# A change to a kernel

A Trainium2 kernel in raw Bass. Each change is traced through the code before it is run; then its result is given, and at the end why.

## The inputs

From the reference program:

~~~python
kernel_name = 'mk_perceiver_d1_seqx_r8_099cb9'
~~~

The reference program's inputs, by name, type and shape:

~~~text
x: float32 [8, 32, 512]
ctx_4096: float32 [8, 512, 512]
L0_xattn_Wq: float32 [1536, 512]
L0_xattn_Wk: float32 [384, 512]
L0_xattn_Wv: float32 [384, 512]
L0_xattn_Wo: float32 [512, 1536]
L0_attn_wq_a: float32 [192, 512]
L0_attn_q_norm_w: float32 [192]
L0_attn_wq_b: float32 [6144, 192]
L0_attn_wkv_a: float32 [128, 512]
L0_attn_kv_norm_w: float32 [64]
L0_attn_wkv_b: float32 [8192, 64]
L0_attn_wo: float32 [512, 4096]
L0_ffn_weight: float16 [512, 512]
L0_ffn_bias: float16 [1, 512]
~~~

## The kernel

This version passes the check below. Parts that the changes do not touch are left out, as marked.

~~~python
from contextlib import ExitStack
import numpy as np
import concourse.bass as bass
from concourse import mybir
ALU = mybir.AluOpType
ACT = mybir.ActivationFunctionType
AX = mybir.AxisListType
F32 = mybir.dt.float32
F32R = mybir.dt.float32r
F16 = mybir.dt.float16
P = 128
B, S, D = 8, 32, 512
TOK = B * S
TT = TOK // P
KC = D // P
CTX = 512
H, KV, HD = 16, 4, 96
G = H // KV
KVD = KV * HD
KEYS = CTX + S
HALF = KEYS // 2
NK = KVD // P
NV = CTX // P
NU = NK + NV
OT = H * HD // P
OG = OT // KV
XSCALE = 1.0 / float(np.sqrt(np.float32(HD)))
NH, NOPE, ROPE, VD = 32, 128, 64, 128
QL, KL = 192, 64
QB = QL - P
LAT = QL + KL + ROPE
MSCALE = 1.0 / float(np.sqrt(np.float32(NOPE + ROPE)))
LN_EPS, RMS_EPS = 1e-5, 1e-6
PAIRS = (B - 4) // 2
WARM = 5
B_PROJ, B_S, B_LAT, B_PAIR = 0, 2, 4, 6
B_TURN, B_OUT = 6, 7
NPAIR = NH // 2
RC = NH // 2 * ROPE
NQUAD = NH // 4
HP = NPAIR // 2
PARTNER = [i ^ 16 for i in range(32)]
def is_first(b):
    return isinstance(b, int) and b == 0
def left(b):
    return B - 1 - b if isinstance(b, int) else B
def each_batch(engine, step):
    step(0, 0)
    with engine.Fori(0, PAIRS) as i:
        for u in (1, 2):
            step(2 * i + u, u % 2)
    for b in range(2 * PAIRS + 1, B):
        step(b, b % 2)
def blocks_of(j):
    out, r = [], 0
    while r < P:
        head, at = divmod(P * j + r, HD)
        n = min(HD - at, P - r)
        out.append((r, head, at, n))
        r += n
    return out
def bits(halves):
    return halves.bitcast(F32)
def build(nc, A, out):
    with ExitStack() as ctx:
        def sb(name, shape, dt=F32, scope=ctx):
            return scope.enter_context(nc.sbuf_tensor(name, shape, dt))
        def sem(name):
            return ctx.enter_context(nc.semaphore(name))
        def overlay(region, nbytes, *groups):
            made = []
            for group in groups:
                with ExitStack() as scope:
                    made.append([sb(n, s, d, scope) for n, s, d in group])
            sb(region, [P, nbytes // 4])
            return made
        ps = ctx.enter_context(nc.psum_tensor("ps", [P, 8, 512], F32))
# ... lines 78 to 119 left out
        (kt0, v0, xl), (oh, mraw0, gap0, wvn, wrh), (qlat,), (och,) = overlay(
            "r_kv", 32768,
            [("kt0", [HD, 2, KV, KEYS], F32R), ("v0", [P, NV + 1, KVD], F32), ("xl", [P, KC, TOK], F32R)],
            [("oh", [P, OT, TOK], F32R), ("mraw0", [P, 4, QL], F32), ("gap0", [P, 256], F32), ("wvn", [P, NH, KL], F32),
             ("wrh", [P, NH, ROPE], F32R)],
            [("qlat", [P, NPAIR, TOK], F32)],
# ... lines 126 to 138 left out
        (klat, kst, pr, pt), (wrs, woxh2, wa01), (wrs_, qpe), (wrs__, ocl) = overlay(
            "r_misc", 25088,
            [("klat", [HD, 2, KV, TOK], F32R), ("kst", [P, 2, NK, CTX], F32R),
             ("pr", [P, KEYS + S * (KV - 1)], F32), ("pt", [P, 512], F32)],
            [("wrs", [P, NH, ROPE], F32R), ("woxh2", [P, 4, D], F32R), ("wa01", [P, 2, LAT], F32)],
            [("wrs_", [P, NH, ROPE], F32R), ("qpe", [P, NPAIR, TOK], F32)],
# ... lines 145 to 159 left out
        rope_scratch = nc.dram_tensor("rope_scratch", [2, 3, P, RC], F32, kind="Internal").ap()
        vlat = nc.dram_tensor("vlat_scratch", [TOK, KVD], F32, kind="Internal").ap()
        QPARTS = H * HD // 512
# ... lines 163 to 198 left out
        s_biased = sem("s_biased")
        sides = (slice(0, D // 2), slice(D // 2, D))
        def side_bank(side):
            return B_S + 1 if side.start == 0 else B_LAT + 1
        s_absorbed, s_absorbed_high, s_absorbed_low = (
            sem(n) for n in ("s_absorbed", "s_absorbed_high", "s_absorbed_low"))
# ... lines 205 to 207 left out
        s_keyT, s_keyT_out, s_key_partner = sem("s_keyT"), sem("s_keyT_out"), sem("s_key_partner")
        s_queries, s_query_lat, s_rope_read = (
            sem(n) for n in ("s_queries", "s_query_lat", "s_rope_read"))
        s_mla_scores, s_mla_masked, s_mla_max, s_mla_shifted, s_mla_exps, s_mla_inverse, s_mla_probs, s_mla_probsT = (
            sem(n) for n in ("s_mla_scores", "s_mla_masked", "s_mla_max", "s_mla_shifted", "s_mla_exps",
                             "s_mla_inverse", "s_mla_probs", "s_mla_probsT"))
        s_weighted, s_weighted_high, s_weighted_low = (
            sem(n) for n in ("s_weighted", "s_weighted_high", "s_weighted_low"))
        s_combined, s_combined_high, s_combined_low = (
            sem(n) for n in ("s_combined", "s_combined_high", "s_combined_low"))
        s_wf_exact = sem("s_wf_exact")
        s_out = sem("s_out")
        mv = small[:, 0:4].rearrange("p (t c) -> p t c", t=TT)
        bns = small[:, 4:16].rearrange("p (t c) -> p t c", t=TT)
        va, sd, rr, nt = (small[:, 16 + 4 * i:20 + 4 * i] for i in range(4))
        nm, rs, ri = (small[:, 32 + 4 * i:36 + 4 * i] for i in range(3))
        ssq = small[:, 44:48]
        vb, sdb, rrb, ntb = (small[:, 188 + 4 * i:192 + 4 * i] for i in range(4))
        mmx = [small[:, 60 + 16 * w:76 + 16 * w] for w in range(4)]
        msum = [small[:, 124 + 16 * w:140 + 16 * w] for w in range(4)]
        block = ctx.enter_context(nc.Block())
        NPRO = NK + H * HD // P + TT
        QTILES = H * HD // P
        def cbank(p):
            if p < 6 or p == 8:
                return B_PAIR + p % 2
            return B_LAT + (p + (p > 8)) % 2
        def pbank(t):
            return B_PAIR + 1 - t
        def xbank(q):
            return 2 * (q % 2)
        def ybank(q):
            return 2 * (q % 2) + 1
        def of_batch(x, h, j):
            return x[:, HP * h:HP * h + HP, :].rearrange("p a (t j s) -> p j t a s", t=TT, j=4)[:, j]
        def kbank(b, par, j):
            return B_PROJ + (j if is_first(b) else (par + j) % 2)
        def sbank(g):
            return B_S + 2 * (g % 2)
        def latents_turned(g):
            return ps[:, sbank(g) + 1, HALF:HALF + P]
        def probs(g, first, last):
            return pr[:, S * g + first:S * g + last]
        def last_turned(i):
            return ps[:, (B_PROJ + 1, B_LAT)[i], 0:TOK].rearrange("p (k c) -> p k c", k=2)
        OPIECES = 1 + OG
        def vbank(b, par, i):
            return B_S + 1 if is_first(b) and i == 0 else B_PROJ + (par + NK + i) % 2
        KDMA, LKDMA = 16 * 6, 16 * 2
        @block.sync
        def _(sp):
            for k in range(KC):
                sp.dma_start(wst[:, 0, k, :], A["wkT"][:, k, :]).then_inc(s_wk[k], 16)
            sp.dma_start(wst[:, 1], A["wvT"]).then_inc(s_wv, 16)
            sp.dma_start(xs[:], A["x"].rearrange("(t p) d -> p t d", p=P)).then_inc(s_x, 16)
            for i in range(QPARTS):
                c = slice(512 * i, 512 * i + 512)
                sp.dma_start(wq[:, :, c], A["wqT"][:, :, c]).then_inc(s_wq[i], 16)
            def context(b):
                sp.wait_ge(s_ctx_low, KC * b)
                for k in range(KC):
                    sp.dma_start(raw[:, k, :], A["ctxT"][b][:, k, :]).then_inc(s_ctx[k], 16)
            def keys(b, par):
                for j in range(NK):
                    sp.wait_ge(s_k_out, NK * b + j + 1)
                    for r, g, at, n in blocks_of(j):
                        sp.dma_start(bits(kt[par][at:at + n, :, g, S:KEYS]),
                                     bits(kst[r:r + n, :, j, :])).then_inc(s_keys, 16)
            def latent_keys(b, par):
                for half in range(2):
                    sp.dma_start(bits(kt[par][:, half, :, 0:S]),
                                 bits(klat[:, half, :, bass.ds(S * b, S)])).then_inc(s_latent_keys[par], 16)
            def latent_values(b, par):
                for g in range(KV):
                    c = slice(HD * g, HD * g + HD)
                    sp.dma_start(vv[par][S * g:S * g + S, NV, c], vlat[bass.ds(S * b, S), c]
                                 ).then_inc(s_latent_values[par], 16)
# ... lines 285 to 305 left out
            def out_weights(n):
                sp.dma_start(woxr[n][:], A["woxT"][:, 4 * n:4 * n + 4, :]).then_inc(s_wox[n], 16)
            def rope_load(c):
                sp.dma_start(rope_raw[c][:], A["wqr"][c]).then_inc(s_rope_raw[c], 16)
            def rope_save(c):
                sp.wait_ge(s_rope_low, c + 1)
                sp.dma_start(rope_scratch[0, c], bits(rope_hi[c])).then_inc(s_rope_saved, 16)
                sp.dma_start(rope_scratch[1, c], bits(rope_lo[c][:])).then_inc(s_rope_saved, 16)
# ... lines 314 to 378 left out
        def _(pool):
            def low(b, par, k):
                pool.wait_ge(s_ctx_high, KC * b + k + 1)
                pool.tensor_tensor(hl[par][:, k, :], raw[:, k, :], hh[par][:, k, :],
                                   ALU.subtract).then_inc(s_ctx_low, 1)
            def queries(b, par):
                pool.tensor_copy(qc[par][:, 0], qT[:, :, bass.ds(b * S, S)]).then_inc(s_q_high, 1)
            pool.memset(kpT[:], 0.0).then_inc(s_zeroed, 1)
            pool.memset(v0[:, NV, :], 0.0).then_inc(s_zeroed, 1)
            for k in range(KC):
                pool.wait_ge(s_wv_high, k + 1)
                pool.tensor_tensor(wvl[:, k, :], wst[:, 1, k, :], wvh[:, k, :], ALU.subtract).then_inc(s_wv_split, 1)
            for m in range(QTILES):
                c = slice(P * (m % 4), P * (m % 4) + P)
                pool.wait_ge(s_wq_high, m + 1)
                pool.tensor_tensor(hl1[:, :, c], wq[:, :, P * m:P * m + P], hh1[:, :, c],
                                   ALU.subtract).then_inc(s_wq_low, 1)
            pool.wait_ge(s_wq_low, QTILES)
            pool.memset(v1[:, NV, :], 0.0).then_inc(s_zeroed, 1)
            pool.wait_ge(s_q_high, 1)
            queries(1, 1)
            def ahead_of(b, par):
                if left(b) >= 2:
                    for k in range(KC):
                        low(b + 2, par, k)
                    pool.wait_ge(s_scores, KV * (b + 1))
                    queries(b + 2, par)
            def rope_low(c):
                pool.wait_ge(s_rope_high, c + 1)
                pool.tensor_tensor(rope_lo[c][:], rope_raw[c][:], rope_hi[c], ALU.subtract).then_inc(s_rope_low, 1)
            def wox_low(first, last):
                for i in range(first, last):
                    pool.wait_ge(s_wox_high, i + 1)
                    n, at = i // 4, i % 4
                    pool.tensor_tensor(woxl[n][:, at, :], woxr[n][:, at, :], woxh[n][:, at, :],
                                       ALU.subtract).then_inc(s_wox_low, 1)
            def half_low(i):
                c = slice(OT // 2 * i, OT // 2 * i + OT // 2)
                pool.wait_ge(s_half_high, i + 1)
                pool.tensor_tensor(ol[:, c, 0:P], outT[:, c, 0:P], oh[:, c, 0:P], ALU.subtract
                                   ).then_inc(s_half_split, 1)
            def beside(b, par):
                ahead_of(b, par)
                if is_first(b):
                    rope_low(0)
                    rope_low(1)
                if left(b) == 2:
                    rope_low(2)
# ... lines 427 to 431 left out
            def stat(tile):
                return tile.unsqueeze(2).to_broadcast([P, 16, 32])
            def shift(u):
                sc = pm[:, u, :].rearrange("p (a t) -> p a t", a=16)
                pool.wait_ge(s_mla_max, u + 1)
                pool.tensor_tensor(sc, sc, stat(mmx[u]), ALU.subtract).then_inc(s_mla_shifted, 1)
            def norm(u):
                sc = pm[:, u, :].rearrange("p (a t) -> p a t", a=16)
                pool.wait_ge(s_mla_inverse, u + 1)
                pool.tensor_tensor(sc, sc, stat(msum[u]), ALU.mult).then_inc(s_mla_probs, 1)
# ... lines 442 to 452 left out
        def _(act):
            for k in range(KC):
                act.dma_start(raw[:, k, :], A["ctxT"][0][:, k, :]).then_inc(s_ctx[k], 16)
            for k in range(KC):
                act.wait_ge(s_ctx[k], 16)
                act.copy(hh0[:, k, :], raw[:, k, :]).then_inc(s_ctx_high, 1)
            act.dma_start(ident[:], A["ident"]).then_inc(s_const, 16)
            act.dma_start(ropek[:], A["ropek"]).then_inc(s_const, 16)
# ... lines 461 to 465 left out
            def root(n, lo, hi):
                act.wait_ge(s_var, n)
                act.activation(sd[:, lo:hi], va[:, lo:hi], ACT.Sqrt).then_inc(s_sd, 1)
            def rms_root(n, t):
                act.wait_ge(s_var, n)
                act.activation(sdb[:, 2 * t:2 * t + 2], vb[:, 2 * t:2 * t + 2], ACT.Sqrt).then_inc(s_sd, 1)
            def wox_high(first, last):
                for i in range(first, last):
                    n, at = i // 4, i % 4
                    if at == 0:
                        act.wait_ge(s_wox[n], 16)
                    if i == 4:
                        act.wait_ge(s_q_low, B)
                    if i == 8:
                        act.wait_ge(s_keys, KDMA * B)
                    act.copy(woxh[n][:, at, :], woxr[n][:, at, :]).then_inc(s_wox_high, 1)
            def half_high(i):
                if i == 0:
                    act.wait_ge(s_scores, KV * (B - 1))
                c = slice(OT // 2 * i, OT // 2 * i + OT // 2)
                act.copy(oh[:, c, 0:P], outT[:, c, 0:P]).then_inc(s_half_high, 1)
            def rope_high(c):
                act.wait_ge(s_rope_raw[c], 16)
                act.copy(rope_hi[c], rope_raw[c][:]).then_inc(s_rope_high, 1)
            def turn_out(n, bank, dst, first=0, last=TT):
                for t in range(first, last):
                    act.wait_ge(s_xn_turned, TT * n + t + 1)
                    act.copy(dst[:, :, P * t:P * t + P],
                             ps[:, bank + t, :].rearrange("p (k c) -> p k c", k=KC)).then_inc(s_xnT, 1)
            def v_out(b, par, i):
                n = NU * b + NK + i
                act.wait_ge(s_projected, n + 1)
                act.copy(vv[par][:, i, :], ps[:, vbank(b, par, i), 0:KVD]).then_inc(s_v_out, 1)
            for j in range(NK):
                act.wait_ge(s_projected, j + 1)
                act.copy(kst[:, 0, j, :], ps[:, kbank(0, 0, j), :]).then_inc(s_k_high, 1)
            root(1, 0, TT)
            for i in range(NV - 1):
# ... lines 504 to 506 left out
            for m in range(NPRO):
# ... lines 508 to 517 left out
                else:
                    act.copy(dst, src).then_inc(s_lat_out, 1)
                if NK <= m < NK + QTILES and (m - NK) % 2:
                    act.wait_ge(s_klat, 16 * 6)
# ... lines 522 to 524 left out
            def k_high(b, par, j):
                if j == 0:
                    act.wait_ge(s_keys, KDMA * b)
                act.wait_ge(s_projected, NU * b + j + 1)
                act.copy(kst[:, 0, j, :], ps[:, kbank(b, par, j), :]).then_inc(s_k_high, 1)
            def exps(n, g):
                act.wait_ge(s_negmax, n + 1)
                act.activation(probs(g, 0, KEYS).rearrange("p (a k) -> p a k", a=2), ps[:, sbank(g):sbank(g) + 2, 0:HALF], ACT.Exp,
                               bias=nm[:, g:g + 1], accum_out=rs[:, g:g + 1]).then_inc(s_exps, 1)
# ... lines 534 to 536 left out
            def softmax(b, par):
                first, more, ahead = is_first(b), left(b) >= 1, left(b) >= 2
                for g in range(KV):
# ... lines 540 to 551 left out
                    if not (first and g == 0):
                        act.wait_ge(s_attended, n)
                    act.copy(pt[:], ps[:, B_TURN, :]).then_inc(s_probsT, 1)
                    if more and g < 2:
                        v_out(b + 1, 1 - par, 2 * g)
# ... lines 557 to 572 left out
            def absorbed_high(m):
                bank = B_S if m % 2 == 0 else B_PAIR
                act.wait_ge(s_absorbed, m + 1)
                act.copy(wah[:, 8 * m:8 * m + 8, :],
                         ps[:, bank, :].rearrange("p (h c) -> p h c", h=8)).then_inc(s_absorbed_high, 1)
                act.copy(was[0:QB, 8 * m:8 * m + 8, :],
                         ps[0:QB, bank + 1, :].rearrange("p (h c) -> p h c", h=8)).then_inc(s_absorbed_high, 1)
            def latent_squares(t):
                act.wait_ge(s_latents, t + 1)
                act.activation(xn[:, t, 0:QL], ps[:, B_LAT + t, 0:QL], ACT.Square,
                               accum_out=ssq[:, 2 * t:2 * t + 1]).then_inc(s_squares, 1)
                act.activation(xn[:, t, QL:QL + KL], ps[:, B_LAT + t, QL:QL + KL], ACT.Square,
                               accum_out=ssq[:, 2 * t + 1:2 * t + 2]).then_inc(s_squares, 1)
            def absorb_out(m):
                act.wait_ge(s_absorb_raw, m + 1)
                bank = B_S if m % 2 == 0 else B_PAIR
                for i in range(2):
                    act.copy(mraw[m][:, 2 * i:2 * i + 2, :],
                             ps[:, bank + i, 0:2 * QL].rearrange("p (a q) -> p a q", a=2)).then_inc(s_absorb_out, 1)
            root(2, 0, 1)
            act.wait_ge(s_rope_saved, 96)
            turn_out(1, B_PROJ, xnT, 0, 1)
            absorb_out(0)
            root(3, 1, 2)
            absorb_out(1)
            latent_squares(0)
            turn_out(1, B_PROJ, xnT, 1, 2)
            rms_root(4, 0)
            absorbed_high(0)
            absorbed_high(1)
            latent_squares(1)
            rms_root(5, 1)
            absorb_out(2)
            absorb_out(3)
            act.wait_ge(s_latT, 1)
            act.copy(qlah[:], ps[:, B_PROJ, 0:TOK]).then_inc(s_latT_high, 1)
            act.copy(qlbh[:], ps[:, B_PROJ, TOK:2 * TOK]).then_inc(s_latT_high, 1)
            absorbed_high(2)
            def key_out():
                act.wait_ge(s_keyT, 1)
                act.copy(kpT[:, 0:2], ps[:, B_LAT, :].rearrange("p (a t) -> p a t", a=2)).then_inc(s_keyT_out, 1)
            def query_lat(q):
                act.wait_ge(s_queries, 2 * q + 2)
                act.copy(qlat[:, 2 * q:2 * q + 2, :],
                         ps[:, xbank(q), :].rearrange("p (i c) -> p i c", i=2)).then_inc(s_query_lat, 1)
            def latent_exps(w):
                act.wait_ge(s_mla_shifted, w + 1)
                act.activation(pm[:, w, :], pm[:, w, :], ACT.Exp, scale=MSCALE).then_inc(s_mla_exps, 1)
            def combined_high(p):
                act.wait_ge(s_combined, p + 1)
                act.copy(wc[p // 4][:, 2 * (p % 4), :], ps[:, cbank(p), :]).then_inc(s_combined_high, 1)
            def weighted_high(h):
                act.wait_ge(s_weighted, h + 1)
                for j in range(4):
                    act.copy(of_batch(och, h, j),
                             ps[:, j, :].rearrange("p (t a s) -> p t a s", t=TT, a=HP)).then_inc(s_weighted_high, 1)
            query_lat(0)
            absorbed_high(3)
            query_lat(1)
            key_out()
            query_lat(2)
            query_lat(3)
            query_lat(4)
            combined_high(0)
            combined_high(1)
            combined_high(2)
            combined_high(3)
            query_lat(5)
            latent_exps(0)
            query_lat(6)
            latent_exps(1)
            query_lat(7)
            combined_high(4)
            combined_high(5)
            weighted_high(0)
            combined_high(6)
            combined_high(7)
            combined_high(8)
            latent_exps(2)
            combined_high(9)
            latent_exps(3)
            for p in range(10, 13):
                combined_high(p)
            weighted_high(1)
            for p in range(13, NPAIR):
                combined_high(p)
            root(6, 0, 1)
            turn_out(2, B_PROJ, x3h, 0, 1)
            root(7, 1, 2)
            for i in range(2):
                act.wait_ge(s_xn_turned, 2 * TT + 2 + i)
                act.copy(x3h[:, 2 * i:2 * i + 2, P:TOK], last_turned(i)).then_inc(s_xnT, 1)
            act.wait_ge(s_residual, 2 * TT + 2)
            act.dma_start(out[P:TOK, sides[0]], xs[:, 1, sides[0]]).then_inc(s_out, 16)
        @block.vector
        def _(dve):
            chain = [0, 0]
            def link(ins):
                chain[0] += 1
                ins.then_inc(s_link, 1)
                dve.wait_ge(s_link, chain[0] + chain[1])
            def inverse_root(n, lo, hi, cols=(va, sd, rr, nt)):
                va, sd, rr, nt = (c[:, lo:hi] for c in cols)
                dve.wait_ge(s_sd, n)
                link(dve.reciprocal(rr, sd))
                if hi - lo == 1:
                    link(dve.scalar_tensor_tensor(out=nt, in0=va, scalar=rr, in1=rr, op0=ALU.mult, op1=ALU.mult))
                else:
                    link(dve.tensor_tensor(nt, rr, rr, ALU.mult))
                    link(dve.tensor_tensor(nt, nt, va, ALU.mult))
                link(dve.tensor_scalar(nt, nt, -0.5, 1.5, ALU.mult, ALU.add))
                link(dve.tensor_tensor(rr, rr, nt, ALU.mult))
            def stats(t):
                link(dve.bn_stats(bns[:, t, :], xs[:, t, :]))
                link(dve.bn_aggr(mv[:, t, :], bns[:, t, :]))
            def normalise(n, lo, hi):
                dve.tensor_scalar(va[:, lo:hi], mv[:, lo:hi, 1], LN_EPS, None, ALU.add).then_inc(s_var, 1)
                inverse_root(n, lo, hi)
                for t in range(lo, hi):
                    dve.tensor_scalar(xn[:, t, :], xs[:, t, :], mv[:, t, 0:1], rr[:, t:t + 1],
                                      ALU.subtract, ALU.mult).then_inc(s_xn, 1)
            def high(b, par, k):
                dve.wait_ge(s_ctx[k], 16 * (b + 1))
                dve.tensor_copy(hh[par][:, k, :], raw[:, k, :]).then_inc(s_ctx_high, 1)
            def turn_low(n, bank, hi, lo, first=0, last=TT):
                for t in range(first, last):
                    c = slice(P * t, P * t + P)
                    dve.wait_ge(s_xnT, TT * n + t + 1)
                    dve.tensor_tensor(lo[:, :, c], ps[:, bank + t, :].rearrange("p (k c) -> p k c", k=KC), hi[:, :, c],
                                      ALU.subtract).then_inc(s_xnT_low, 1)
            def k_low(b, par, j):
                dve.wait_ge(s_k_high, NK * b + j + 1)
                dve.tensor_tensor(kst[:, 1, j, :], ps[:, kbank(b, par, j), :], kst[:, 0, j, :], ALU.subtract
                                  ).then_inc(s_k_out, 1)
            for k in range(KC):
                dve.wait_ge(s_wk[k], 16)
                link(dve.tensor_copy(wkh[:, k, :], wst[:, 0, k, :]))
                dve.tensor_tensor(wkl[:, k, :], wst[:, 0, k, :], wkh[:, k, :], ALU.subtract).then_inc(s_wk_split, 1)
                dve.wait_ge(s_ctx_high, k + 1)
                dve.tensor_tensor(hl0[:, k, :], raw[:, k, :], hh0[:, k, :], ALU.subtract).then_inc(s_ctx_low, 1)
            dve.wait_ge(s_wv, 16)
            def wv_high(k):
                dve.tensor_copy(wvh[:, k, :], wst[:, 1, k, :]).then_inc(s_wv_high, 1)
# ... lines 716 to 723 left out
            def wq_high(m):
                if m >= 4:
                    dve.wait_ge(s_lat_units, NK + m - 3)
                if m % 4 == 0:
                    dve.wait_ge(s_wq[m // 4], 16)
                c = slice(P * (m % 4), P * (m % 4) + P)
                dve.tensor_copy(hh1[:, :, c], wq[:, :, P * m:P * m + P]).then_inc(s_wq_high, 1)
# ... lines 731 to 733 left out
            for m in range(NK):
                dve.wait_ge(s_lat_out, m + 1)
                dve.tensor_tensor(klst[:, 1, m, :], ps[:, B_LAT + m % 4, 0:TOK], klst[:, 0, m, :],
                                  ALU.subtract).then_inc(s_klst_low, 1)
            for m in range(4, QTILES):
                wq_high(m)
            dve.wait_ge(s_lat_units, NK + QTILES)
            for k in range(KC):
                high(1, 1, k)
                dve.wait_ge(s_ctx_high, KC + k + 1)
                dve.tensor_tensor(hl1[:, k, :], raw[:, k, :], hh1[:, k, :], ALU.subtract).then_inc(s_ctx_low, 1)
            dve.wait_ge(s_qT, 16 * 24)
            dve.tensor_copy(qc[0][:, 0], qT[:, :, 0:S]).then_inc(s_q_high, 1)
            def query_low(b, par):
                dve.wait_ge(s_q_high, b + 1)
                dve.tensor_tensor(qc[par][:, 1], qT[:, :, bass.ds(b * S, S)], qc[par][:, 0], ALU.subtract
                                  ).then_inc(s_q_low, 1)
            query_low(0, 0)
            query_low(1, 1)
            def o_out(b, first, last):
                n, c = last - first, bass.ds(S * b, S)
                o = ps[:, B_OUT, P * first:P * last].rearrange("p (g h s) -> p g h s", g=n, s=S)
                to = outT[:, OG * first:OG * last, c].rearrange("p (g h) s -> p g h s", g=n)
                dve.tensor_copy(to[0:HD], o[0:HD, :, 0:OG]).then_inc(s_placed, 1)
                for i in range(OG):
                    dve.tensor_copy(to[HD:P, :, i], o[32 * i:32 * i + 32, :, OG]).then_inc(s_placed, 1)
            def o_split(g):
                dve.wait_ge(s_placed, OPIECES * (B + g))
                c = slice(OG * g, OG * g + OG)
                link(dve.tensor_copy(oh[:, c, P:TOK], outT[:, c, P:TOK]))
                dve.tensor_tensor(ol[:, c, P:TOK], outT[:, c, P:TOK], oh[:, c, P:TOK], ALU.subtract
                                  ).then_inc(s_out_split, 1)
            def largest_negated(n, g):
                dve.wait_ge(s_scores, n + 1)
                dve.tensor_reduce(nm[:, g:g + 1], ps[:, sbank(g):sbank(g) + 2, 0:HALF], AX.XY, ALU.max, negate=True
                                  ).then_inc(s_negmax, 1)
            def scaled(n, g):
                dve.wait_ge(s_exps, n + 1)
                link(dve.reciprocal(ri[:, g:g + 1], rs[:, g:g + 1]))
                p = probs(g, 0, KEYS)
                dve.tensor_scalar(p, p, ri[:, g:g + 1], None, ALU.mult).then_inc(s_probs, 1)
            def residual(t):
                dve.wait_ge(s_product, t + 1)
                dve.tensor_tensor(xs[:, t, :], xs[:, t, :], ps[:, B_PROJ + t, :], ALU.add).then_inc(s_residual, 1)
                dve.wait_ge(s_residual, t + 1)
                stats(t)
# ... lines 780 to 837 left out
            def absorbed_low(m):
                absorbed_low_first(m)
                absorbed_low_rest(m)
            def absorbed_low_first(m):
                bank, r = B_S if m % 2 == 0 else B_PAIR, slice(8 * m, 8 * m + 8)
                dve.wait_ge(s_absorbed_high, 2 * m + 1)
                dve.tensor_tensor(wal[:, r, :], ps[:, bank, :].rearrange("p (h c) -> p h c", h=8),
                                  wah[:, r, :], ALU.subtract).then_inc(s_absorbed_low, 1)
            def absorbed_low_rest(m):
                bank, r = B_S if m % 2 == 0 else B_PAIR, slice(8 * m, 8 * m + 8)
                dve.wait_ge(s_absorbed_high, 2 * m + 2)
                dve.tensor_tensor(was[QB:P, r, :], ps[0:QB, bank + 1, :].rearrange("p (h c) -> p h c", h=8),
                                  was[0:QB, r, :], ALU.subtract).then_inc(s_absorbed_low, 1)
            def rms(t):
                dve.wait_ge(s_squares, 2 * t + 2)
                link(dve.tensor_scalar(vb[:, 2 * t:2 * t + 1], ssq[:, 2 * t:2 * t + 1], 1.0 / QL, RMS_EPS,
                                       ALU.mult, ALU.add))
                dve.tensor_scalar(vb[:, 2 * t + 1:2 * t + 2], ssq[:, 2 * t + 1:2 * t + 2], 1.0 / KL, RMS_EPS,
                                  ALU.mult, ALU.add).then_inc(s_var, 1)
                inverse_root(4 + t, 2 * t, 2 * t + 2, (vb, sdb, rrb, ntb))
            def both(cols):
                return cols.unsqueeze(1).to_broadcast([P, 2, KL])
# ... lines 860 to 870 left out
            dve.wait_ge(s_latT_high, 2)
            dve.tensor_tensor(qlal[:], ps[:, B_PROJ, 0:TOK], qlah[:], ALU.subtract).then_inc(s_latT_low, 1)
            dve.tensor_tensor(qlbl[:], ps[:, B_PROJ, TOK:2 * TOK], qlbh[:], ALU.subtract).then_inc(s_latT_low, 1)
            absorbed_low(2)
            for t in range(TT):
# ... lines 876 to 882 left out
            rot = xn[:, 0, 256:512].rearrange("p (a t c) -> p a t c", a=4, t=TT)
            for i, (a, w) in enumerate(((x1, cos), (x2, sin), (x1, sin), (x2, cos))):
                link(dve.tensor_tensor(rot[:, i], a, w, ALU.mult))
            for t in range(TT):
                r = [rot[:, i, t].rearrange("p (u c) -> p u c", u=2).unsqueeze(1).to_broadcast([P, 2, 2, 16])
                     for i in range(4)]
                turned = kp[:, t, 1].rearrange("p d (u x c) -> p x d u c", u=2, x=2)
                dve.tensor_tensor(turned[:, 0], r[0], r[1], ALU.subtract).then_inc(s_normed, 1)
                dve.tensor_tensor(turned[:, 1], r[2], r[3], ALU.add).then_inc(s_normed, 1)
            def rope(q):
                dve.wait_ge(s_queries, 2 * q + 1)
                y = ps[:, ybank(q), :].rearrange("p (a s) -> p a s", s=S)
                cos, sin = (ropeq[:, i:i + 1, :].to_broadcast([P, 2 * B, S]) for i in range(2))
                dve.tensor_tensor(qpe[:, 2 * q:2 * q + 2, :].rearrange("p i (b s) -> p (i b) s", s=S), y, cos,
                                  ALU.mult).then_inc(s_rope_read, 1)
                dve.tensor_tensor(qsn[:, 2 * q:2 * q + 2, :].rearrange("p i (b s) -> p (i b) s", s=S), y, sin,
                                  ALU.mult).then_inc(s_rope_read, 1)
            def mask(u):
                dve.wait_ge(s_mla_scores, u // 2 + 1)
                dve.tensor_tensor(ptm[:, u, :].rearrange("p (a q) -> p a q", a=16),
                                  ps[:, B_LAT + u % 2, :].rearrange("p (a q) -> p a q", a=16),
                                  cap[:].unsqueeze(1).to_broadcast([P, 16, 32]), ALU.min).then_inc(s_mla_masked, 1)
            def largest(u):
                dve.wait_ge(s_mla_masked, u + 1)
                link(dve.transpose(pm[:, u, :], ptm[:, u, :]))
                dve.tensor_reduce(mmx[u], pm[:, u, :].rearrange("p (a t) -> p a t", a=16), AX.X, ALU.max
                                  ).then_inc(s_mla_max, 1)
            def total(u):
                dve.wait_ge(s_mla_exps, u + 1)
                link(dve.tensor_reduce(msum[u], pm[:, u, :].rearrange("p (a t) -> p a t", a=16), AX.X, ALU.add))
                dve.reciprocal(msum[u], msum[u]).then_inc(s_mla_inverse, 1)
            def back(u):
                dve.wait_ge(s_mla_probs, u + 1)
                dve.transpose(ptm[:, u, :], pm[:, u, :]).then_inc(s_mla_probsT, 1)
            def combined_low(p):
                dve.wait_ge(s_combined_high, p + 1)
                at = 2 * (p % 4)
                dve.tensor_tensor(wc[p // 4][:, at + 1, :], ps[:, cbank(p), :], wc[p // 4][:, at, :],
                                  ALU.subtract).then_inc(s_combined_low, 1)
            def weighted_low(h):
                for j in range(4):
                    dve.wait_ge(s_weighted_high, 4 * h + j + 1)
                    dve.tensor_tensor(of_batch(ocl, h, j), ps[:, j, :].rearrange("p (t a s) -> p t a s", t=TT, a=HP),
                                      of_batch(och, h, j), ALU.subtract).then_inc(s_weighted_low, 1)
            rope(0)
            absorbed_low(3)
            rope(1)
            dve.wait_ge(s_keyT_out, 1)
            dve.stream_shuffle(kpT[:, 2], kpT[:, 1], PARTNER).then_inc(s_key_partner, 1)
            rope(2)
            rope(3)
            rope(4)
            combined_low(0)
            combined_low(1)
            mask(0)
            mask(1)
            combined_low(2)
            combined_low(3)
            rope(5)
            largest(0)
            largest(1)
            rope(6)
            rope(7)
            total(0)
            total(1)
            combined_low(4)
            back(0)
            back(1)
            mask(2)
            mask(3)
            combined_low(5)
            weighted_low(0)
            combined_low(6)
            combined_low(7)
            largest(2)
            combined_low(8)
            largest(3)
# ... lines 960 to 972 left out
            for t in range(TT):
# ... lines 974 to 976 left out
                stats(t)
                dve.tensor_scalar(xn[:, t, :], xs[:, t, :], mv[:, t, 0:1], None, ALU.subtract).then_inc(s_xn, 1)
                dve.tensor_scalar(va[:, t:t + 1], mv[:, t:t + 1, 1], LN_EPS, None, ALU.add).then_inc(s_var, 1)
                if t == 0:
# ... lines 981 to 983 left out
            def finish(t):
                dve.wait_ge(s_product, 2 * TT + t + 1)
                dve.scalar_tensor_tensor(out=xs[:, t, :], in0=ps[:, B_S + t, :], scalar=rr[:, t:t + 1],
                                         in1=xs[:, t, :], op0=ALU.mult, op1=ALU.add).then_inc(s_residual, 1)
            finish(0)
            for i in range(2):
                c = slice(2 * i, 2 * i + 2)
                dve.wait_ge(s_xnT, 2 * TT + 2 + i)
                dve.tensor_tensor(x3l[:, c, P:TOK], last_turned(i), x3h[:, c, P:TOK], ALU.subtract).then_inc(s_xnT_low, 1)
            inverse_root(7, 1, 2)
            dve.wait_ge(s_biased, 1)
# ... lines 995 to 999 left out
        def _(pe):
            def three(o, stationary, moving, first, last):
                (wh, wl), (mh, ml) = stationary, moving
                for i, (w, m) in enumerate(((wh, mh), (wl, mh), (wh, ml))):
                    mm = pe.matmul(o, w, m, start=first and i == 0, stop=last and i == 2)
                return mm
# ... lines 1006 to 1044 left out
            def turn(n, bank, first=0, last=TT):
                for t in range(first, last):
                    pe.wait_ge(s_xn, TT * n + t + 1)
                    for k in range(KC):
                        tr = pe.transpose(ps[:, bank + t, P * k:P * k + P], xn[:, t, P * k:P * k + P], ident[:])
                    tr.then_inc(s_xn_turned, 1)
# ... lines 1051 to 1127 left out
            def attended_lat(par, g):
                return pe.matmul(ps[0:HD, B_OUT, P * g:P * g + P], vv[par][:, NV, HD * g:HD * g + HD], pt4[:],
                                 start=False, stop=True, skip_group_check=True)
            def attended_lats(b, par):
                pe.wait_ge(s_probsT_lat, b + 1)
                pe.wait_ge(s_latent_values[par], 32 * (b + 2 - par))
                for g in range(KV):
                    mm = attended_lat(par, g)
                mm.then_inc(s_attended_lat, 1)
# ... lines 1137 to 1203 left out
            def absorb(m):
                bank = B_S if m % 2 == 0 else B_PAIR
                pe.wait_ge(s_absorb_out, 2 * m + 2)
                for i in range(4):
                    pe.transpose(ps[:, bank, P * i:P * i + P], mraw[m][:, i, 0:P], ident[:])
                    tr = pe.transpose(ps[0:QB, bank + 1, P * i:P * i + P], mraw[m][:, i, P:QL], ident[:])
                tr.then_inc(s_absorbed, 1)
            def latents(t):
                if t == 0:
                    pe.wait_ge(s_wa, 32)
                pe.wait_ge(s_xnT, TT + t + 1)
                for k in range(KC):
                    mm = pe.matmul(ps[:, B_LAT + t, 0:LAT], xnT[:, k, P * t:P * t + P], wa[k],
                                   start=(k == 0), stop=(k == KC - 1))
                mm.then_inc(s_latents, 1)
            def turn_queries(t):
                pe.wait_ge(s_normed, 2 * t + 2)
                pe.transpose(ps[:, B_PROJ, P * t:P * t + P], ql[:, t, 0:P], ident[:])
                tr = pe.transpose(ps[:, B_PROJ, TOK + P * t:TOK + P * t + P], ql[:, t, P:P + 2 * QB], ident[:])
                if t == TT - 1:
                    tr.then_inc(s_latT, 1)
            def turn_keys():
                pe.wait_ge(s_normed, 4 * TT)
                for t in range(TT):
                    pe.transpose(ps[:, B_LAT, P * t:P * t + P], kp[:, t, 0].rearrange("p d c -> p (d c)"), ident[:])
                    tr = pe.transpose(ps[:, B_LAT, TOK + P * t:TOK + P * t + P],
                                      kp[:, t, 1].rearrange("p d c -> p (d c)"), ident[:])
                tr.then_inc(s_keyT, 1)
            def block(w, heads):
                return w[:, heads, :].rearrange("p h c -> p (h c)")
            def queries(q):
# ... lines 1235 to 1241 left out
                for bank, (wh, wl, ws) in ((ybank(q), (wrh, wrl, wrs)), (xbank(q), (wah, wal, was))):
                    for i in range(2):
                        r = slice(4 * q + 2 * i, 4 * q + 2 * i + 2)
                        o = ps[:, bank, TOK * i:TOK * i + TOK]
                        three(o, (block(wh, r), block(wl, r)), (qlah[:], qlal[:]), True, False)
# ... lines 1247 to 1249 left out
            def latent_scores(h):
# ... lines 1251 to 1255 left out
                for t in range(TT):
                    for part, moving in enumerate((qlat, qpe, qsn)):
                        for j in range(4):
                            at = P * t + S * j
                            for odd in range(2):
                                r = slice(KL * odd, KL * odd + KL)
                                mm = pe.matmul(ps[S * j:S * j + S, B_LAT + odd, TOK * t:TOK * t + TOK],
                                               kpT[r, part, at:at + S], moving[r, HP * h:HP * h + HP, at:at + S],
                                               start=(part == 0), stop=(part == 2))
                mm.then_inc(s_mla_scores, 1)
            def combine(p):
                if 2 <= p < 6 or p > 10:
                    pe.wait_ge(s_combined_low, p - 1)
                if p == 8:
                    pe.wait_ge(s_combined_low, 5)
                if p in (9, 10):
                    pe.wait_ge(s_combined_low, p - 2)
                if p == 0:
                    pe.wait_ge(s_wvn, 16)
                    pe.wait_ge(s_absorbed_low, 8)
                if p in (6, 7):
                    pe.wait_ge(s_mla_masked, p - 3)
                if p % 4 == 0:
                    pe.wait_ge(s_wo[p // 4], 16)
                for odd in range(2):
                    h = 2 * p + odd
                    mm = pe.matmul(ps[KL * odd:KL * odd + KL, cbank(p), :], wvn[:, h, :], wo[h // 8][:, h % 8, :],
                                   start=True, stop=True)
                mm.then_inc(s_combined, 1)
            def weighted(h):
                pe.wait_ge(s_mla_probsT, 2 * h + 2)
                if h == 0:
                    pe.wait_ge(s_query_lat, NQUAD)
                    pe.wait_ge(s_rope_read, 2 * NQUAD)
                else:
                    pe.wait_ge(s_weighted_low, 4)
                for t in range(TT):
                    for odd in range(2):
                        for j in range(4):
                            r = slice(S * j, S * j + S)
                            mm = pe.matmul(ps[KL * odd:KL * odd + KL, j, TOK * t:TOK * t + TOK], kp[r, t, 0, 0, :],
                                           ptm[r, 2 * h + odd, TOK * t:TOK * t + TOK], start=True, stop=True)
                mm.then_inc(s_weighted, 1)
            def product(h, t, first, last):
                c = slice(P * t, P * t + P)
                pe.wait_ge(s_weighted_low, 4 * h + 4)
                if h == 0 and first == 0:
                    pe.wait_ge(s_combined_low, 6 + 3 * t)
                for p in range(HP * h + first, HP * h + last):
                    pe.wait_ge(s_combined_low, p + 1)
                    w, at = wc[p // 4], 2 * (p % 4)
                    mm = three(ps[:, pbank(t), :], (och[:, p, c], ocl[:, p, c]), (w[:, at, :], w[:, at + 1, :]),
                               p == 0, p == NPAIR - 1)
                if HP * h + last == NPAIR:
                    mm.then_inc(s_product, 1)
            absorb_raw(0)
            absorb_raw(1)
            latents(0)
            turn(1, B_PROJ, 1, 2)
            absorb(0)
            absorb(1)
            latents(1)
            absorb_raw(2)
            absorb_raw(3)
            turn_queries(0)
            turn_queries(1)
            absorb(2)
            absorb(3)
            pe.wait_ge(s_wr, 16 * 8)
            pe.wait_ge(s_latT_high, 2)
            pe.wait_ge(s_latT_low, 2)
            queries(0)
            queries(1)
            turn_keys()
            queries(2)
            queries(3)
            queries(4)
            combine(0)
            combine(1)
# ... lines 1335 to 1348 left out
            combine(10)
            product(0, 0, 4, HP)
            combine(11)
            combine(12)
# ... lines 1353 to 1355 left out
            combine(14)
            product(0, 1, 4, HP)
            combine(15)
            for t in range(TT):
                if t == 1:
                    product(1, t, 0, HP - 3)
                    turn(2, B_PROJ, 0, 1)
                    product(1, t, HP - 3, HP)
                else:
                    product(1, t, 0, HP)
            pe.wait_ge(s_wf_exact, 1)
            def feed(t, half, k):
                return pe.matmul(ps[:, B_S + t, :], half[:, k, P * t:P * t + P], wf[:, k, :],
                                 start=(k == 0 and half is x3h), stop=(k == KC - 1 and half is x3l))
# ... lines 1370 to 1381 left out
            def feed_side(half, k, side):
                return pe.matmul(ps[:, side_bank(side), side], half[:, k, P:TOK], wf[:, k, side],
                                 start=(k == 0 and half is x3h), stop=(k == KC - 1 and half is x3l))
# ... lines 1385 to 1396 left out
def lay_out(a):
    f = {k: np.ascontiguousarray(v) for k, v in a.items()}
    def chunks(w):
        return w.T.reshape(KC, P, w.shape[0]).transpose(1, 0, 2)
    def packed(w):
        w = np.concatenate([w[:, :OG], w[:, OG].reshape(KV, OG, HD // OG, D)], 2)
        return w.reshape(OT, P, D).transpose(1, 0, 2)
# ... lines 1404 to 1412 left out
    freqs = np.tile(swap // 2, 2)
    sign = np.tile(np.where(swap % 2, -1.0, 1.0), 2).astype(np.float32)
# ... lines 1415 to 1417 left out
    d = {
# ... lines 1419 to 1432 left out
        "ropek": np.tile(np.stack([cos, sin], 1), (4, 1, 1)), "ropeq": ropeq, "cap": np.tile(cap, (4, 1)),
    }
    return {k: np.ascontiguousarray(v) for k, v in d.items()}
def kernel(**inputs):
    from concourse import bacc
    from concourse.bass_utils import run_bass_kernel_spmd
    nc = bacc.Bacc("TRN2", target_bir_lowering=False, num_devices=1)
    arrays = lay_out({k: np.asarray(v) for k, v in inputs.items()})
    aps = {k: nc.dram_tensor("in_" + k, v.shape, mybir.dt.from_np(v.dtype), kind="ExternalInput").ap()
           for k, v in arrays.items()}
    out = nc.dram_tensor("out_0", (TOK, D), F32, kind="ExternalOutput").ap()
    build(nc, aps, out)
    r = run_bass_kernel_spmd(nc, [{"in_" + k: v for k, v in arrays.items()}], core_ids=[0])
    return r.results[0]["out_0"].reshape(B, S, D)
~~~

## The check

Each version is built for the chip and then run in the instruction-level simulator with its race detector on. The run must end, and the outputs must be finite and agree with the reference within bounds. A version can fail by a data race, a semaphore race, a deadlock, NaN or inf, wrong values, a read of memory that it has not written, or a refusal by the build. The simulator fills memory that was never written with NaN and refuses most reads of bytes that still belong to an earlier tile.

## Change 1, to the kernel above

~~~diff
--- before.py
+++ after.py
@@ -238,6 +238,8 @@
             return 2 * (q % 2)
         def ybank(q):
             return 2 * (q % 2) + 1
+        def token_parts(h):
+            return (slice(0, TT),) if h else (slice(0, 1), slice(1, TT))
         def of_batch(x, h, j):
             return x[:, HP * h:HP * h + HP, :].rearrange("p a (t j s) -> p j t a s", t=TT, j=4)[:, j]
         def kbank(b, par, j):
@@ -623,9 +625,11 @@
                 act.copy(wc[p // 4][:, 2 * (p % 4), :], ps[:, cbank(p), :]).then_inc(s_combined_high, 1)
             def weighted_high(h):
                 act.wait_ge(s_weighted, h + 1)
-                for j in range(4):
-                    act.copy(of_batch(och, h, j),
-                             ps[:, j, :].rearrange("p (t a s) -> p t a s", t=TT, a=HP)).then_inc(s_weighted_high, 1)
+                for r in token_parts(h):
+                    for j in range(4):
+                        act.copy(of_batch(och, h, j)[:, r],
+                                 ps[:, j, :].rearrange("p (t a s) -> p t a s", t=TT, a=HP)[:, r]
+                                 ).then_inc(s_weighted_high, 1)
             query_lat(0)
             absorbed_high(3)
             query_lat(1)
@@ -920,10 +924,12 @@
                 dve.tensor_tensor(wc[p // 4][:, at + 1, :], ps[:, cbank(p), :], wc[p // 4][:, at, :],
                                   ALU.subtract).then_inc(s_combined_low, 1)
             def weighted_low(h):
-                for j in range(4):
-                    dve.wait_ge(s_weighted_high, 4 * h + j + 1)
-                    dve.tensor_tensor(of_batch(ocl, h, j), ps[:, j, :].rearrange("p (t a s) -> p t a s", t=TT, a=HP),
-                                      of_batch(och, h, j), ALU.subtract).then_inc(s_weighted_low, 1)
+                for i, r in enumerate(token_parts(h)):
+                    for j in range(4):
+                        dve.wait_ge(s_weighted_high, 8 * h + 4 * i + j + 1)
+                        dve.tensor_tensor(of_batch(ocl, h, j)[:, r],
+                                          ps[:, j, :].rearrange("p (t a s) -> p t a s", t=TT, a=HP)[:, r],
+                                          of_batch(och, h, j)[:, r], ALU.subtract).then_inc(s_weighted_low, 1)
             rope(0)
             absorbed_low(3)
             rope(1)
@@ -1288,7 +1294,7 @@
                     pe.wait_ge(s_query_lat, NQUAD)
                     pe.wait_ge(s_rope_read, 2 * NQUAD)
                 else:
-                    pe.wait_ge(s_weighted_low, 4)
+                    pe.wait_ge(s_weighted_low, 8)
                 for t in range(TT):
                     for odd in range(2):
                         for j in range(4):
@@ -1298,7 +1304,7 @@
                 mm.then_inc(s_weighted, 1)
             def product(h, t, first, last):
                 c = slice(P * t, P * t + P)
-                pe.wait_ge(s_weighted_low, 4 * h + 4)
+                pe.wait_ge(s_weighted_low, 12 if h else 4 * t + 4)
                 if h == 0 and first == 0:
                     pe.wait_ge(s_combined_low, 6 + 3 * t)
                 for p in range(HP * h + first, HP * h + last):
~~~

### Trace

**1. Hunks in order.**
- `token_parts(h)` is new: two slices of the t axis for h=0 (`0:1`, `1:2`), one (`0:2`) for h=1.
- `weighted_high`: ScalarE copies of PSUM banks 0..3 into `och`, now split by t for h=0; increments `s_weighted_high`.
- `weighted_low`: VectorE subtracts into `ocl`, split the same way; the wait becomes `8 * h + 4 * i + j + 1`; increments `s_weighted_low`.
- `weighted`: for h=1 the wait goes from 4 to 8.
- `product`: the wait goes from `4 * h + 4` to `12 if h else 4 * t + 4`.

**2. Shapes.** `of_batch` rearranges to `p j t a s` and takes `[:, j]`, leaving `p t a s` = [128, 2, 8, 32]. `[:, r]` therefore cuts t, giving [128, 1, 8, 32] for h=0. The PSUM view `p (t a s) -> p t a s` has 512 = 2·8·32 columns and is cut on the same axis. Slice 0 is columns 0..255 and slice 1 is columns 256..511. Dim 0 stays the partition axis, and each VectorE subtract still has only one PSUM input. `token_parts` is defined in `build` ahead of the engine blocks, so both closures see it.

**3. Counting `s_weighted_high`.** For h=0, ScalarE increments in the order (t0: j=0..3), (t1: j=0..3), reaching 1..8. For h=1 it has one part and reaches 9..12. VectorE waits: h=0, i=0 gives 1,2,3,4; i=1 gives 5,6,7,8; h=1, i=0 gives 9,10,11,12. Each wait matches the copy that fills the same (t, j) piece. One engine makes all the printed increments, and the PSUM page calls its queue strict FIFO, so no foreign increment meets a wait among the printed lines.

**4. Counting `s_weighted_low`.** VectorE makes 8 increments for h=0 and 4 for h=1, 12 in all. `weighted(1)` waits for 8. Would a leftover 4 have let TensorE overwrite columns 256..511 of banks 0..3 before they were read? The line is now `pe.wait_ge(s_weighted_low, 8)`, and each subtract follows its ScalarE copy, so both readers of every bank are finished.

**5. `product(0, 0, ...)`.** The wait is 4: all four j pieces of t=0. The reads are `och[:, p, c]` and `ocl[:, p, c]` with c = 0..127 and p in 0..7. The t=0 pieces cover columns S·j..S·j+31 for j=0..3, which is 0..127, for a = 0..7. Every byte read has been written, since the fourth low implies the fourth high through `wait_ge(s_weighted_high, 4)`. Meanwhile ScalarE and VectorE may be writing t=1, columns 128..255 of the same rows; those bytes are disjoint from c.

**6. `product(0, 1, ...)` and h=1.** For t=1 the wait is 8, covering columns 128..255. For h=1 the wait is 12, all of p=8..15 for both t. The former total was 8, and 12 is the new one. The later printed `turn(2, B_PROJ, 0, 1)` writes bank 0 after `product(1, 1, 0, HP - 3)`, whose wait for 12 covers the last readers of bank 0.

**7. Earlier start of `product(0, 0)`.** It can now begin about half of `weighted_low(0)` sooner. Does its output bank become free in time? `pbank(0)` is 7. `cbank` uses bank 7 for p=1,3,5, and `pe.wait_ge(s_combined_low, 6 + 3 * t)` gives 6, so the p=5 subtract is done. For t=1, bank 6 was last used by p=8, and 6+3=9 covers it. Operands `wc` are guarded by `p + 1`. None of this leaned on the old weighted wait.

**8. Overlays.** `och` lies over `qlat`, and `ocl` shares `r_misc` with `qpe`. The first write to either still follows `s_weighted` ≥ 1, the end of `weighted(0)`. The split adds no earlier first write. Whether `latent_scores(1)` is ordered before that sits partly in left-out lines, and the change does not alter it.

**9. Deadlock.** ScalarE makes all 8 copies of h=0 behind one wait and then goes to `combined_high(6)`. VectorE does `weighted_low(0)` before `combined_low(6)`. Neither sequence gained a wait on anything later in the other, and TensorE's thresholds 4, 8, 12 are all reached.

**10. Bank sharing between ScalarE and VectorE.** Formerly ScalarE left bank j for good before VectorE entered it. Now ScalarE returns to bank 0 for t=1 at its fifth copy, and no wait orders that after VectorE's first subtract from bank 0. The PSUM page of the Trainium skill counts two such reads at once as a collision, reads against reads included. Does it occur? Both are reads of disjoint columns, so no value can change by memory order. With both engines ready, VectorE's piece 0 starts as ScalarE's piece 1 does. By the Vector page's cycle formulas a 256-column piece takes about (172+256)/1.2 = 357 ns on ScalarE and (120+256)/0.96 = 392 ns on VectorE. Piece 0 would be over near 750 ns, against about 1430 ns for ScalarE's return. The gap is nearly two pieces and shrinks by about 35 ns each, so the engines stay on different banks.

**11. Limit of step 10.** That is timing, not a semaphore. VectorE first has `mask(2)`, `mask(3)` and `combined_low(5)`; if these hold it late, its pieces could fall beside ScalarE's second pass. The order of `latent_scores(1)` against `weighted(0)` is in left-out TensorE lines, so this stays open as a possible bank conflict between two reads.

**12. Weighing.** Counts, shapes and bytes agree throughout. The only open fault is the unordered read pair of step 10, possible on some schedules and harmless to values. The riskiest new access is TensorE's read of t=0 in `product(0, 0)` while t=1 is being written, closed by `12 if h else 4 * t + 4` together with the disjoint columns. The forecast is a pass, with a bank conflict as the main alternative.

Verdict before the run: it passes the check (chance of passing: 77 in 100).

### Result

The version failed with a data race.

~~~text
PsumBankConflict: PSUM bank conflict (core 0): DVE READ(ps) and the earlier Activation READ(ps) both use PSUM bank 0, partitions 0-31, and nothing orders them: the earlier instruction is Activation instruction #234 and engine DVE is only synchronized with Activation instructions through #230.
Prior Instruction I-1065 : ACT TensorCopy out=[dt.float32r@och_set+128:[[4096, 128], [256, 8], [1, 32]]] in=[dt.float32@ps_set+256:[[4096, 128], [1, 256]]]  update:S[s_weighted_high]++1
Current Instruction I-1851 : DVE TensorTensor wait:S[s_weighted_high]>=1 out=[dt.float32r@ocl_set:[[4096, 128], [256, 8], [1, 32]]] in=[dt.float32@ps_set:[[4096, 128], [1, 256]], dt.float32r@och_set:[[4096, 128], [256, 8], [1, 32]]] op=AluOpType.subtract  update:S[s_weighted_low]++1
~~~

## Trying a fix

Step 10 found it: ACT #234 reads `ps_set+256`, bank 0's t=1 copy, but DVE's wait `s_weighted_high>=1` orders it only through #230. Banks 1 to 3 share it. DVE must wait for count `j + 5`; ScalarE then needs no return wait.

~~~diff
--- before.py
+++ after.py
@@ -925,7 +925,7 @@
                                   ALU.subtract).then_inc(s_combined_low, 1)
             def weighted_low(h):
-                for i, r in enumerate(token_parts(h)):
+                for r in token_parts(h):
                     for j in range(4):
-                        dve.wait_ge(s_weighted_high, 8 * h + 4 * i + j + 1)
+                        dve.wait_ge(s_weighted_high, 4 * h + j + 5)
                         dve.tensor_tensor(of_batch(ocl, h, j)[:, r],
                                           ps[:, j, :].rearrange("p (t a s) -> p t a s", t=TT, a=HP)[:, r],
~~~

For h=0 both passes wait for 5..8, so ScalarE has made its last read of bank j; for h=1 the waits stay 9..12. `weighted(1)` overwrites the banks only after 8 lows. ScalarE's copies wait for no low, so no cycle of waits appears. `product(0, 0)` can still start after four lows. The remaining risk is a fault hidden behind this one, in the overlays or left-out lines, and it looks small. Chance of passing: 93 in 100.

The patched version passed the check.

The run confirms that waits 5..8 clear the conflict with no deadlock; no chip ran the patched version. The fault is cured by order, at the price of overlap: VectorE's t=0 subtracts no longer run beside ScalarE's first four copies. `product(0, 0)` keeps its wait of 4. A wait on `s_weighted_low` before ScalarE's second pass would be another place. The forecast's "its last read of bank j" holds for h=0; `weighted_high(1)` reads the banks again. "ScalarE's copies wait for no low" holds for h=0 only as well: the copies of h=1 wait for `weighted(1)`, which waits for eight lows, all of h=0, so there is still no cycle.

## Why change 1 failed

Two engines on one PSUM bank and quadrant need an order between them even when both only read disjoint columns. The rule is in the PSUM page of the Trainium skill. Before the change ScalarE read each bank once per h, so VectorE's wait `4 * h + j + 1` followed its last read of that bank for that h; `weighted(1)` and its own waits guarded the next.

On a chip, an actual overlap raises `PSUM_COLLISION` and mostly gives wrong reads. Whether these two would overlap in time was not run.

The trace in hindsight. Step 10 found the exact pair, "no wait orders that after VectorE's first subtract from bank 0", and then closed it with cycle formulas: "the engines stay on different banks". Estimated durations were taken as an order, although step 11 itself says "That is timing, not a semaphore". The check asks for a semaphore path, so the version fails whatever the estimate gives. Step 12's "harmless to values" is false as well: the PSUM page says colliding readers mostly get wrong data. Step 10's "no value can change by memory order" leaves that out. Its "left bank j for good" is true only within one h, since `weighted_high(1)` read the banks again before the change too.

The counts in steps 3 to 6 hold, and so does step 9. In the patched version the fourth low implies all eight highs, so ScalarE no longer writes t=1 beside `product(0, 0)` as step 5 allowed; VectorE still may.

To carry over. When a per-bank PSUM hand-off between two engines is split into several passes over the same banks, check that a semaphore orders each engine's accesses to a bank and quadrant against the other's, the first engine's return to it included, even if both only read disjoint columns; time estimates do not replace that wait.
